# A change to a kernel

A Trainium2 kernel in raw Bass. Each change is traced through the code before it is run; then its result is given, and at the end why.

## The inputs

From the reference program:

~~~python
kernel_name = 'mk_flamingo_gated_d1_seqx_r4_378b94'
~~~

The reference program's inputs, by name, type and shape:

~~~text
x: float32 [16, 256, 256]
ctx_1024: float32 [16, 256, 256]
g_xattn: float32 [1]
g_ffn: float32 [1]
L0_xattn_gamma_media: float32 [256]
L0_xattn_beta_media: float32 [256]
L0_xattn_gamma_lat: float32 [256]
L0_xattn_beta_lat: float32 [256]
L0_xattn_Wq: float32 [256, 1024]
L0_xattn_bq: float32 [1024]
L0_xattn_Wkv: float32 [256, 2048]
L0_xattn_bkv: float32 [2048]
L0_xattn_Wo: float32 [1024, 256]
L0_xattn_bo: float32 [256]
L0_ffn_Wg: float32 [256, 8]
L0_ffn_bg: float32 [8]
L0_ffn_W1: float32 [8, 256, 1024]
L0_ffn_b1: float32 [8, 1024]
L0_ffn_W2: float32 [8, 1024, 256]
L0_ffn_b2: float32 [8, 256]
~~~

## The kernel

This version passes the check below. Parts that the changes do not touch are left out, as marked.

~~~python
from contextlib import ExitStack
import concourse.bass as bass
from concourse import mybir
F32 = mybir.dt.float32
F32R = mybir.dt.float32r
I32 = mybir.dt.int32
U32 = mybir.dt.uint32
ALU = mybir.AluOpType
ACT = mybir.ActivationFunctionType
AX_X = mybir.AxisListType.X
P = 128
B, T, D = 16, 256, 256
H, DH = 8, 128
INNER = H * DH
KEYS = 2 * T
E, F, TOP = 8, 1024, 2
# ... lines 17 to 19 left out
KD = D // P
TT = T // P
JT = KEYS // P
STEPS = B * H
TOKENS = B * T
TOK_TILES = TOKENS // P
PAIRS = TOKENS * TOP
SUB = 2
TILE = SUB * P
# ... lines 29 to 38 stand in the diff
LISTS = E * LIST_TILES + LATE_SUB
HALF = INNER // 2
FT = F // P
PB = 2
PAIR_N = FT // PB
PAIR_W = PB * P
N_PAIRS = N_TILES * PAIR_N
N_RAW, N_PH, N_HS, N_HT, N_XT, N_XG, N_YO = 2, 3, 2, 3, 2, 2, 2
N_W1S = PAIR_N
LAG = 2
LEAD = 2
# ... lines 50 to 56 left out
E_STEP = 5
W_STEP = 6
# ... lines 59 to 66 stand in the diff
    for i in range(STEPS + 2):
        units = []
# ... lines 69 to 85 left out
    after = [(kind, B - 1) for kind in "tgr"]
# ... lines 87 to 89 left out
        self.eng, self.sem, self.n = eng, sem, 0
    def mark(self, instruction):
        self.n += 1
        instruction.then_inc(self.sem, 1)
    def wait(self):
        self.eng.wait_ge(self.sem, self.n)
# ... lines 96 to 100 left out
def build(nc, A):
    before, steps, after = plan_units()
    order = before + [u for s in steps for u in s] + after
    number = {u: n for n, u in enumerate(order)}
# ... lines 105 to 108 left out
    with ExitStack() as top:
        def sem(name):
            return top.enter_context(nc.semaphore(name))
        def alloc(stack, name, shape, dt=F32):
            return stack.enter_context(nc.sbuf_tensor(name, shape, dt))
# ... lines 114 to 116 left out
        ident = alloc(top, "ident", [P, P])
        iota8 = alloc(top, "iota8", [P, E])
        lane = alloc(top, "lane", [P, 1])
        lists = dict(
            ids=alloc(top, "ids", [P, TOK_TILES]),
# ... lines 122 to 127 stand in the diff
            slot=alloc(top, "slot", [P, N_SUB], I32),
            wcol=alloc(top, "wcol", [P, N_SUB]),
            wjunk=alloc(top, "wjunk", [P, E]),
            warm=alloc(top, "warm", [P, E]),
# ... lines 132 to 138 stand in the diff
            begin=alloc(top, "begin", [P, E + 1]),
        )
# ... lines 141 to 143 left out
        with ExitStack() as second:
            w2_raw = alloc(second, "w2_raw", [P, E, FT, D])
        with ExitStack() as third:
            work = dict(
# ... lines 148 to 160 stand in the diff
            work.update(
                yo=[alloc(third, f"yo{i}", [P, SUB, D]) for i in range(N_YO)],
                b2=alloc(third, "b2", [P, E * D]),
            )
            w1_raw = {1: alloc(third, "w1_raw1", [P, KD, F])}
# ... lines 166 to 168 left out
            work.update(
                xg=[[alloc(third, f"xg{i}_{s}", [P, ROW]) for s in range(SUB)] for i in range(N_XG)],
# ... lines 171 to 174 left out
        dram = dict(
            xhat=nc.dram_tensor("xhat_rows", (TOKENS + P, ROW), F32, kind="Internal").ap(),
            lists=nc.dram_tensor("expert_lists", (LISTS, P), F32, kind="Internal").ap(),
        )
# ... lines 179 to 220 left out
def layer(nc, programs, A, sem, alloc, space, early, step, work, lists, ident, iota8, lane, dram,
# ... lines 222 to 226 left out
    with ExitStack() as ctx:
# ... lines 228 to 276 left out
        ones = late("ones", [P, P])
        start = late("start", [P, E])
        counts = late("counts", [P, 2, E, TT])
        total = late("total", [P, E])
# ... lines 281 to 283 left out
        by_place = late("by_place", [P, E, E])
        tiles_i = late("tiles_i", [P, E], I32)
        tiles = late("tiles", [P, E])
        length = late("length", [P, E + 1])
        end = late("end", [P, E + 1])
        zero = late("zero", [P, E + 1])
        offset = late("offset", [P, E + 1])
# ... lines 291 to 303 left out
        rs_a = sb("rs_a", [P, 4])
# ... lines 305 to 316 stand in the diff
                return banks.enter_context(nc.psum_tensor(name, [P, 512], F32))
# ... lines 318 to 329 left out
        order = before + [u for s in steps for u in s] + after
# ... lines 331 to 354 left out
        s_pthi, s_ptlo = sem("pt_hi"), sem("pt_lo")
# ... lines 356 to 361 left out
        s_x2st = [sem(f"x2_stored{i}") for i in range(2)]
        s_rowst = [sem(f"rows_stored{i}") for i in range(2)]
        s_pad, s_listed, s_row = sem("padding_rows"), sem("listed"), sem("row_ready")
        s_padz, s_chosen, s_place, s_routing = sem("padding_zero"), sem("chosen"), sem("places"), sem("routing_consts")
        s_dve, s_pool = sem("dve_self"), sem("pool_self")
        s_early, s_early_names, s_early_token = sem("home_known"), sem("early_names_in"), sem("early_tokens")
        s_w1 = [sem(f"w1_in{i}") for i in range(N_RAW)]
        s_w2 = [sem(f"w2_in{i}") for i in range(E)]
        s_b1, s_b2, s_home_b2 = sem("b1_in"), sem("b2_in"), sem("home_b2_in")
        s_g = [sem(f"gathered{i}") for i in range(N_XG)]
# ... lines 372 to 406 stand in the diff
        def wait_read(eng, unit):
            eng.wait_ge(s_aread if unit[0] in "zt" else s_read, read_number[unit] + 1)
# ... lines 409 to 438 left out
        def _(sp):
# ... lines 440 to 484 left out
            def load_w2(at):
                e = read_int(sp, order_i, at, E - 1)
                sp.dma_start(w2_raw[:, at, :, :],
                             A["L0_ffn_W2"][bass.ds(e, 1), :, :].rearrange("o (g p) d -> p (o g) d", p=P))\
                    .then_inc(s_w2[at], 16)
            def load_w1(t):
                e = expert_of(sp, t)
                sp.dma_start(w1_raw[w1_at(t)[0]][:, :, :],
                             A["L0_ffn_W1"][bass.ds(e, 1), :, :].rearrange("o (k p) f -> p (o k) f", p=P))\
                    .then_inc(s_w1[w1_at(t)[0]], 16)
# ... lines 495 to 505 stand in the diff
                load_w2(1)
            for b in range(B):
# ... lines 508 to 521 stand in the diff
                    load(b + 3)
# ... lines 523 to 536 stand in the diff
        def _(pool):
            own = Later(pool, s_pool)
            pool.memset(ident[:, :], 0.0).then_inc(s_ident0, 1)
# ... lines 540 to 590 left out
            def routing_constants():
# ... lines 592 to 595 left out
                pool.memset(ones[:, :], 1.0).then_inc(s_routing, 1)
# ... lines 597 to 599 left out
                own.wait()
                pool.affine_select(out=below[:, :], in_=below[:, :], compare_op=ALU.is_gt, fill=0.0,
                                   base=0, pattern=[[1, P]], channel_multiplier=-1).then_inc(s_routing, 1)
            def list_tokens(b):
# ... lines 604 to 610 stand in the diff
                        pool.indirect_dma_start(
                            out=dram["lists"].rearrange("l (p o) -> (l p) o", o=1),
                            out_offset=bass.IndirectOffsetOnAxis(ap=place[:, q:q + 1].bitcast(U32), axis=0),
                            in_=ids[:, TT * b + t:TT * b + t + 1], in_offset=None,
                        ).then_inc(s_listed, 16)
            def split_kv(c):
                wait_read(pool, ("z", (c, KD - 1)))
                if c >= 2:
                    pool.wait_ge(s_full, number["q", H * (c - 1) - 1] + 1)
# ... lines 620 to 631 left out
            def gather(t, s):
                if t >= N_XG:
                    pool.wait_ge(s_px, t - N_XG + 1)
                    pool.wait_ge(s_w, SUB * (t - N_XG + 1))
                u = SUB * t + s
                source = dram["xhat"][0:EARLY_B * T, :] if t < EARLY else dram["xhat"]
                pool.indirect_dma_start(
                    out=xg[t % N_XG][s][:, :], out_offset=None, in_=source,
                    in_offset=bass.IndirectOffsetOnAxis(ap=token[:, u:u + 1].bitcast(U32), axis=0),
                ).then_inc(s_g[t % N_XG], 16)
            def scatter(t, s):
                u = SUB * t + s
                pool.wait_ge(s_yo, u + 1)
                if u:
                    pool.wait_ge(s_add, 16 * u)
                else:
                    for i in range(2):
                        pool.wait_ge(s_x2st[i], 16 * (B // 2))
                pool.indirect_dma_start(
# ... lines 651 to 664 stand in the diff
            routing_constants()
            prepare_a(1)
            for i in range(STEPS + 2):
# ... lines 668 to 680 left out
                if i == GATHER_STEP:
                    pool.wait_ge(s_early_token, 1)
                    for k in range(2):
                        pool.wait_ge(s_rowst[k], 16 * (EARLY_B // 2))
                if GATHER_STEP <= i < GATHER_STEP + N_XG:
                    for s in range(SUB):
                        gather(i - GATHER_STEP, s)
# ... lines 688 to 716 stand in the diff
        def _(act):
# ... lines 718 to 752 left out
            def hi_x(t):
                act.wait_ge(s_px, t + 1)
                if t >= N_XT:
                    act.wait_ge(s_ph, PAIR_N * (t - N_XT + 1))
# ... lines 757 to 763 stand in the diff
            def w1_hi(n):
                t, j = divmod(n, PAIR_N)
                buffer, filled = w1_at(t)
                act.wait_ge(s_w1[buffer], 16 * filled)
                if n >= N_W1S:
                    act.wait_ge(s_ph, n - N_W1S + 1)
                act.activation(w1s[n % N_W1S][0][:, :, :], w1_raw[buffer][:, :, j * PAIR_W:(j + 1) * PAIR_W],
                               ACT.Copy).then_inc(s_w1hi, 1)
            def silu(n, e):
                j = n % PAIR_N
                act.wait_ge(s_ph, n + 1)
                if n >= N_HS:
                    act.wait_ge(s_hlo, n - N_HS + 1)
                for g in range(PB):
                    last = act.activation(hs[n % N_HS][:, g, :], ph[n % N_PH][:, g * TILE:(g + 1) * TILE], ACT.Silu,
                                          bias=b1t[:, bass.ds(e * FT + (PB * j + g), 1)])
                last.then_inc(s_silu, 1)
            def hi_h(n):
                act.wait_ge(s_silu, n + 1)
                if n >= N_HT:
                    act.wait_ge(s_l2, n - N_HT + 1)
                act.activation(ht[n % N_HT][0][:, :, :], hs[n % N_HS][:, :, :], ACT.Copy).then_inc(s_hhi, 1)
# ... lines 786 to 797 left out
            for i in range(STEPS + 2):
                units = [u for u in steps[i] if u in hi_number]
                if 1 <= i <= STEPS:
                    for t in range(2):
                        act.wait_ge(s_turn, 2 * (i - 1) + t + 1)
# ... lines 803 to 809 stand in the diff
                if i < STEPS:
                    exp(i, 0)
                    exp(i, 1)
# ... lines 813 to 851 stand in the diff
                while piece < w2_by(n):
                    w2_hi(piece)
                    piece += 1
        @program("tensor")
        def _(pe):
            def unit(kind, at):
# ... lines 858 to 928 left out
            def out_proj(n):
                b, h = n // H, n % H
                wait_read(pe, ("o", n))
                if h == 0 and b:
                    pe.wait_ge(s_projr, b)
                for t in range(TT):
                    last = product(pe, proj[:, t * D:(t + 1) * D], [s[:, t * P:(t + 1) * P] for s in ot[n % 2]],
                                   [s[:, h, :] for s in wo], h == 0 and t == 0, h == H - 1,
                                   skip_group_check=True)
                if h == H - 1:
                    last.then_inc(s_proj, 1)
            def turn_x(t):
                pe.wait_ge(s_g[t % N_XG], 16 * SUB * (t // N_XG + 1))
                if t >= 3:
                    pe.wait_ge(s_xlo, t - 1)
                for k in range(KD):
                    for s in range(SUB):
                        last = pe.transpose(turned_bank(t)[:, (k * SUB + s) * P:(k * SUB + s + 1) * P],
                                            xg[t % N_XG][s][:, k * P:(k + 1) * P], ident[:, :])
                last.then_inc(s_px, 1)
            def hidden(n):
# ... lines 950 to 955 left out
                for g in range(PB):
                    for k in range(KD):
                        last = product(pe, ph[n % N_PH][:, g * TILE:(g + 1) * TILE],
                                       [s[:, k, g * P:(g + 1) * P] for s in w1s[n % N_W1S]],
                                       [s[:, k, :] for s in xt[t % N_XT]], k == 0, k == KD - 1)
                last.then_inc(s_ph, 1)
# ... lines 962 to 979 stand in the diff
                        last = product(pe, py[t % 2][:, s * D:(s + 1) * D],
                                       [h[:, g, s * P:(s + 1) * P] for h in ht[n % N_HT]], right,
                                       j == 0 and g == 0 and s == 0, j == PAIR_N - 1 and g == PB - 1,
                                       skip_group_check=True)
# ... lines 984 to 994 stand in the diff
                    weights_split(pe, u[0])
                unit(*u)
            for i in range(STEPS + 2):
                if i == 1:
# ... lines 999 to 1041 stand in the diff
            def moments(name, tiles, mv, done, used, turn, at=0):
                dve.wait_ge(used, turn)
                for n, t in enumerate(tiles, at):
                    own.mark(dve.bn_stats(stats[name][:, n, :], t))
                own.wait()
# ... lines 1047 to 1160 left out
            def maximum(n):
# ... lines 1162 to 1164 left out
                own.wait()
                dve.tensor_scalar(nbias[:, n % 2, :], smax[:, n % 2, :], -SCALE, None, ALU.mult).then_inc(s_max, 1)
            def reciprocal_sum(n):
                dve.wait_ge(s_exp, TT * (n + 1))
                dve.reciprocal(rsum[:, n % 2, :], ssum[:, n % 2, :]).then_inc(s_rsum, 1)
            def find_home():
# ... lines 1171 to 1193 stand in the diff
                    own.wait()
                own.wait()
# ... lines 1196 to 1200 left out
                                     ALU.logical_shift_right))
                do(dve.tensor_copy(tiles[:, :], tiles_i[:, :]))
# ... lines 1203 to 1209 stand in the diff
                own.mark(dve.tensor_tensor(jump[:, :], offset[:, 1:E + 1], offset[:, 0:E], ALU.subtract))
                do(dve.tensor_scalar(gone[:, :], end[:, 0:E], lane[:, 0:1], None, ALU.is_le))
                own.mark(dve.scalar_tensor_tensor(out=by_place[:, 0, 0:E], in0=gone[:, :], scalar=1.0, in1=jump[:, :],
                                                  op0=ALU.mult, op1=ALU.mult, accum_out=skipped[:, :]))
                do(dve.scalar_tensor_tensor(out=by_place[:, 1, 0:E - 1], in0=gone[:, 0:E - 1], scalar=1.0,
                                            in1=gone[:, 0:E - 1], op0=ALU.mult, op1=ALU.mult,
# ... lines 1216 to 1241 stand in the diff
                dve.tensor_tensor(lo[:, :, :], turned_bank(t)[:, :].rearrange("p (k t) -> p k t", k=KD),
                                  hi[:, :, :].bitcast(F32), ALU.subtract).then_inc(s_xlo, 1)
            def w1_lo(n):
                t, j = divmod(n, PAIR_N)
                dve.wait_ge(s_w1hi, w1_number(n) + 1)
                hi, lo = w1s[n % N_W1S]
# ... lines 1248 to 1254 stand in the diff
                dve.wait_ge(s_hhi, n + 1)
                hi, lo = ht[n % N_HT]
                dve.tensor_tensor(lo[:, :, :], hs[n % N_HS][:, :, :], hi[:, :, :].bitcast(F32), ALU.subtract)\
                    .then_inc(s_hlo, 1)
            def take_weights(t):
                dve.wait_ge(s_g[t % N_XG], 16 * SUB * (t // N_XG + 1))
                for s in range(SUB):
# ... lines 1262 to 1280 stand in the diff
                    dve.wait_ge(s_add, 16 * SUB * (t - N_YO + 1))
                dve.tensor_tensor(yo[t % N_YO][:, :, :], py[t % 2][:, :].rearrange("p (s d) -> p s d", s=SUB),
                                  bias.unsqueeze(1).to_broadcast([P, SUB, D]), ALU.add).then_inc(s_pyr, 1)
# ... lines 1284 to 1310 left out
            for i in range(STEPS + 2):
# ... lines 1312 to 1314 left out
                if 1 <= i <= STEPS:
                    for t in range(2):
                        dve.wait_ge(s_pthi, 2 * (i - 1) + t + 1)
                        dve.tensor_tensor(pt[1][:, 2 * t:2 * t + 2, :],
# ... lines 1319 to 1324 stand in the diff
                if i < STEPS:
# ... lines 1326 to 1337 left out
                            part(b - 1)
# ... lines 1339 to 1388 stand in the diff
_INS = ['x', 'ctx_1024', 'g_xattn', 'g_ffn', 'L0_xattn_gamma_media', 'L0_xattn_beta_media', 'L0_xattn_gamma_lat',
# ... lines 1390 to 1405 left out
~~~

## The check

Each version is built for the chip and then run in the instruction-level simulator with its race detector on. The run must end, and the outputs must be finite and agree with the reference within bounds. A version can fail by a data race, a semaphore race, a deadlock, NaN or inf, wrong values, a read of memory that it has not written, or a refusal by the build. The simulator fills memory that was never written with NaN and refuses most reads of bytes that still belong to an earlier tile.

## Change 1, to the kernel above

~~~diff
--- before.py
+++ after.py
@@ -29,10 +29,12 @@
 N_TILES = (PAIRS + E * (TILE - 1)) // TILE
 N_SUB = N_TILES * SUB
 ROW = D + E
-EARLY = 3
+HOME_TILES = (3, 2)
+EARLY = sum(HOME_TILES)
 EARLY_B = 14
-HOME_TILES = EARLY + 1
-assert EARLY_B * T * TOP // E > EARLY * TILE
+assert EARLY_B * T * TOP // E > HOME_TILES[0] * TILE
+assert -(-EARLY_B * T * (TOP - 1) // (E - 1)) >= HOME_TILES[1] * TILE
+HOME_SUB = [n * SUB for n in HOME_TILES]
 EARLY_SUB = EARLY * SUB
 LATE_SUB = N_SUB - EARLY_SUB
 LIST_TILES = TOKENS // P
@@ -59,8 +61,9 @@
 L_STEP = 7
 HOME_STEP = EARLY_B * H + H
 GATHER_STEP = HOME_STEP + 2
-W1_STEP = HOME_STEP + 3
-W2_STEPS = {STEPS - 3: (0, 1), STEPS - 2: (2, 3), STEPS - 1: (4, 5), STEPS: (6, 7)}
+W1_STEP = HOME_STEP + 2
+W2_STEPS = {STEPS - 1: (0, 1), STEPS: (2, 3)}
+NAMES_PAIR = 14
 def plan_units():
     before = [("z", (0, k)) for k in range(KD)] + [("k", 0), ("q", 0)] + [("v", (0, w)) for w in range(JT)]
     steps = []
@@ -122,6 +125,7 @@
             place=alloc(top, "place", [P, TOP * TT], I32),
             row=alloc(top, "row", [P, 1], I32),
             rowslot=alloc(top, "rowslot", [P, 1]),
+            rowexp=alloc(top, "rowexp", [P, 1]),
             token=alloc(top, "token", [P, N_SUB], I32),
             early_names=alloc(top, "early_names", [P, EARLY_SUB]),
             expert=alloc(top, "expert", [P, N_SUB], I32),
@@ -132,7 +136,7 @@
             b1t=alloc(top, "b1t", [P, E * FT]),
             most=alloc(top, "most", [P, 8]),
             most_at=alloc(top, "most_at", [P, 8], U32),
-            home=alloc(top, "home", [P, 1]),
+            home=alloc(top, "home", [P, 2]),
             order_f=alloc(top, "order_f", [P, E]),
             order_i=alloc(top, "order_i", [P, E], I32),
             is_place=alloc(top, "is_place", [P, E, E]),
@@ -148,13 +152,11 @@
                 w2=[alloc(third, f"w2_{s}", [P, E, FT, D], F32R) for s in ("lo", "hi")][::-1],
                 hs=[alloc(third, f"hs{i}", [P, PB, TILE]) for i in range(N_HS)],
                 names=alloc(third, "names", [P, P]),
-                home_b2=alloc(third, "home_b2", [P, D]),
-                slotf=alloc(third, "slotf", [P, LATE_SUB]),
-                slotm=alloc(third, "slotm", [P, LATE_SUB]),
+                home_b2=alloc(third, "home_b2", [P, 2, D]),
                 expf=alloc(third, "expf", [P, LATE_SUB]),
-                diag=alloc(third, "diag", [P, LATE_SUB]),
+                diag=alloc(third, "diag", [P, 2, LATE_SUB]),
             )
-            used = 4 * (P + D + 4 * LATE_SUB)
+            used = 4 * P + 8 * D + -(-4 * LATE_SUB // 32) * 32 + -(-8 * LATE_SUB // 32) * 32
             space(third, "unused_ot", 4 * NARROW - used)
             ht = {i: [alloc(third, f"ht{i}_{s}", [P, PB, TILE], F32R) for s in pair] for i in range(1, N_HT)}
             xt = {1: [alloc(third, f"xt1_{s}", [P, KD, TILE], F32R) for s in pair]}
@@ -305,12 +307,12 @@
         rs_b = sb("rs_b", [P, TT])
         pad_ids = sb("pad_ids", [P, P])
         x2, rows = [x2_0, x2_1], [rows0, rows1]
-        (ids, place, row, rowslot, token, early_names, expert, slot, wcol, wjunk, warm, b1t, most, most_at, home, order_f,
+        (ids, place, row, rowslot, rowexp, token, early_names, expert, slot, wcol, wjunk, warm, b1t, most, most_at, home, order_f,
          order_i, is_place, begin) = (lists[n] for n in (
-             "ids", "place", "row", "rowslot", "token", "early_names", "expert", "slot", "wcol", "wjunk", "warm", "b1t",
+             "ids", "place", "row", "rowslot", "rowexp", "token", "early_names", "expert", "slot", "wcol", "wjunk", "warm", "b1t",
              "most", "most_at", "home", "order_f", "order_i", "is_place", "begin"))
-        (w2, hs, names, home_b2, slotf, slotm, expf, diag, ht, xt, yo, b2, w1_raw, xg, w1s, w2_raw) = (
-            work[n] for n in ("w2", "hs", "names", "home_b2", "slotf", "slotm", "expf", "diag", "ht", "xt", "yo", "b2",
+        (w2, hs, names, home_b2, expf, diag, ht, xt, yo, b2, w1_raw, xg, w1s, w2_raw) = (
+            work[n] for n in ("w2", "hs", "names", "home_b2", "expf", "diag", "ht", "xt", "yo", "b2",
                               "w1_raw", "xg", "w1s", "w2_raw"))
         with ExitStack() as banks:
             def bank(name):
@@ -372,35 +374,40 @@
         s_diag, s_names, s_turned, s_token, s_tables = (
             sem("row_slots"), sem("names_in"), sem("names_turned"), sem("token_ready"), sem("tables"))
         s_w1hi, s_w1lo = sem("w1_hi"), sem("w1_lo")
-        s_w2hi, s_w2lo, s_w2hi_pool, s_w2lo_pool = sem("w2_hi"), sem("w2_lo"), sem("w2_hi_pool"), sem("w2_lo_pool")
+        s_w2hi, s_w2lo = sem("w2_hi"), sem("w2_lo")
         s_px, s_xhi, s_xlo = sem("x_turned"), sem("xt_hi"), sem("xt_lo")
         s_ph, s_silu, s_hhi, s_hlo = sem("hidden"), sem("hidden_act"), sem("ht_hi"), sem("ht_lo")
         s_l2, s_pyr, s_w, s_yo, s_add = sem("y_pair"), sem("y_read"), sem("w_ready"), sem("y_out"), sem("added")
         s_warm = sem("table_warm")
-        N_HOME_READY = 3
-        N_BEGIN = 5
+        N_HOME_READY = 4
         N_TABLES = 3
-        POOL_PLACE = 2
-        W2_ORDER = [1, 0] + [s for s in range(2, E) if s != POOL_PLACE]
-        HOME_W2 = W2_ORDER.index(0) * PAIR_N
-        W2_PIECES = len(W2_ORDER) * PAIR_N
-        W2_BEFORE = 2 * PAIR_N
+        W2_PIECES = E * PAIR_N
+        W2_BEFORE = PAIR_N
         def w2_by(n):
-            return W2_BEFORE + min(W2_PIECES - W2_BEFORE, n + max(0, n - 6))
+            return W2_BEFORE + min(W2_PIECES - W2_BEFORE, n + max(0, n - 12))
         def w2_piece(at, j):
             blocks = slice(PB * j, PB * (j + 1))
             return w2_raw[:, at, blocks, :], w2[0][:, at, blocks, :], w2[1][:, at, blocks, :]
         def w1_at(t):
-            if t < HOME_TILES:
+            if t < HOME_TILES[0]:
                 return 0, 1
-            i, k = (t - HOME_TILES) % N_RAW, (t - HOME_TILES) // N_RAW
-            return i, k + 1 + (i == 0)
+            if t < EARLY:
+                return 0, 2
+            i, k = (t - EARLY) % N_RAW, (t - EARLY) // N_RAW
+            return i, k + 1 + (2 if i == 0 else 0)
         def w1_number(n):
-            return n % PAIR_N if n < HOME_TILES * PAIR_N else n - (HOME_TILES - 1) * PAIR_N
+            t, j = divmod(n, PAIR_N)
+            if t < EARLY:
+                return j + (PAIR_N if t >= HOME_TILES[0] else 0)
+            return n - (EARLY - 2) * PAIR_N
+        def splits_w1(n):
+            return n < N_PAIRS and (n // PAIR_N == HOME_TILES[0] or n // PAIR_N >= EARLY)
+        def home_of(t):
+            return int(t >= HOME_TILES[0])
         def read_int(eng, tensor, column, top):
             return eng.value_load(tensor[0:1, column:column + 1], min_val=0, max_val=top)
         def expert_of(eng, t):
-            return read_int(eng, order_i, 0, E - 1) if t < HOME_TILES else read_int(eng, expert, SUB * t, E - 1)
+            return read_int(eng, order_i, home_of(t), E - 1) if t < EARLY else read_int(eng, expert, SUB * t, E - 1)
         N_ROUTING = 5
         N_PAD = 2 + -(-LISTS // P)
         N_AFFINE, N_BIAS, N_SMALL = 4, 3, 4
@@ -495,11 +502,12 @@
             def load_home():
                 sp.wait_ge(s_early, N_HOME_READY)
                 sp.wait_ge(s_listed, 16 * TOP * TT * EARLY_B)
-                e = read_int(sp, order_i, 0, E - 1)
+                by_expert = dram["lists"][0:E * LIST_TILES, :].rearrange("(e l) p -> e l p", e=E)
                 with nc.allow_non_contiguous_dma(reason="tokens on the partitions"):
-                    sp.dma_start(early_names[:, :], dram["lists"][0:E * LIST_TILES, :]
-                                 .rearrange("(e l) p -> e l p", e=E)[bass.ds(e, 1), 0:EARLY_SUB, :]
-                                 .rearrange("o l p -> p (o l)")).then_inc(s_early_names, 16)
+                    for i, n in enumerate(HOME_SUB):
+                        e = read_int(sp, order_i, i, E - 1)
+                        sp.dma_start(early_names[:, i * HOME_SUB[0]:i * HOME_SUB[0] + n],
+                                     by_expert[bass.ds(e, 1), 0:n, :].rearrange("o l p -> p (o l)"))                            .then_inc(s_early_names, 16)
                 load_w1(0)
                 sp.wait_ge(s_kvt, B)
                 load_w2(0)
@@ -508,14 +516,17 @@
                 if b == EARLY_B:
                     load_home()
                 if b == B - 1:
+                    sp.wait_ge(s_w1lo, PAIR_N)
+                    load_w1(HOME_TILES[0])
                     for kind in "kqv":
                         sp.wait_ge(s_full, max(number[u] for u in number if u[0] == kind) + 1)
                     for at in range(2, E):
                         load_w2(at)
                     sp.wait_ge(s_proj, B)
-                    e = read_int(sp, order_i, 0, E - 1)
-                    sp.dma_start(home_b2[:, :], A["L0_ffn_b2"][bass.ds(e, 1), :].rearrange("o d -> (o d)")
-                                 .partition_broadcast(P)).then_inc(s_home_b2, 16)
+                    for i in range(2):
+                        e = read_int(sp, order_i, i, E - 1)
+                        sp.dma_start(home_b2[:, i, :], A["L0_ffn_b2"][bass.ds(e, 1), :].rearrange("o d -> (o d)")
+                                     .partition_broadcast(P)).then_inc(s_home_b2, 16)
                 sp.wait_ge(s_x2, b + 1)
                 sp.dma_start(ov[b], x2[b % 2][:, :, :]).then_inc(s_x2st[b % 2], 16)
                 if b + 3 < B:
@@ -523,14 +534,14 @@
                 sp.wait_ge(s_rows, b + 1)
                 sp.dma_start(rv[b], rows[b % 2][:, :, :]).then_inc(s_rowst[b % 2], 16)
             sp.wait_ge(s_tables, N_TABLES)
-            sp.wait_ge(s_w1lo, PAIR_N)
-            load_w1(HOME_TILES)
+            sp.wait_ge(s_w1lo, 2 * PAIR_N)
+            load_w1(EARLY)
             for i in range(2):
                 sp.wait_ge(s_x2st[i], 16 * (B // 2))
                 sp.wait_ge(s_rowst[i], 16 * (B // 2))
-            load_w1(HOME_TILES + 1)
+            load_w1(EARLY + 1)
             sp.dma_start(b2[:, :], A["L0_ffn_b2"].rearrange("e d -> (e d)").partition_broadcast(P)).then_inc(s_b2, 16)
-            for t in range(HOME_TILES + N_RAW, N_TILES):
+            for t in range(EARLY + N_RAW, N_TILES):
                 sp.wait_ge(s_w1lo, w1_number(PAIR_N * (t - N_RAW)) + PAIR_N)
                 load_w1(t)
         @program("gpsimd")
@@ -604,7 +615,7 @@
                 pool.wait_ge(s_place, b + 1)
                 pool.wait_ge(s_pad, 16 * N_PAD)
                 if b >= EARLY_B:
-                    pool.wait_ge(s_early_names, 16)
+                    pool.wait_ge(s_early_names, 32)
                 for k in range(TOP):
                     for t in range(TT):
                         q = k * TT + t
@@ -651,14 +662,6 @@
                     out=A["out"], out_offset=bass.IndirectOffsetOnAxis(ap=token[:, u:u + 1].bitcast(U32), axis=0),
                     in_=yo[t % N_YO][:, s, :], in_offset=None, compute_op=ALU.add,
                 ).then_inc(s_add, 16)
-            def split_w2():
-                pool.wait_ge(s_w2[POOL_PLACE], 16)
-                pool.wait_ge(s_ptlo, 2 * STEPS)
-                for j in range(PAIR_N):
-                    raw, hi, lo = w2_piece(POOL_PLACE, j)
-                    pool.tensor_copy(hi, raw).then_inc(s_w2hi_pool, 1)
-                    pool.wait_ge(s_w2hi_pool, j + 1)
-                    pool.tensor_tensor(lo, raw, hi.bitcast(F32), ALU.subtract).then_inc(s_w2lo_pool, 1)
             prepare_a(0)
             prepare_b(0)
             lo_weights(pool, "pool", "v")
@@ -688,29 +691,25 @@
             for s in range(SUB):
                 gather(2, s)
             norm_rows(B - 1)
-            split_w2()
-            list_tokens(B - 1)
-            scatter(0, 0)
-            pool.wait_ge(s_row, 1)
-            pool.wait_ge(s_listed, 16 * TOP * TT * B)
-            pool.indirect_dma_start(
-                out=names[0:LATE_SUB, 0:P], out_offset=None, in_=dram["lists"],
-                in_offset=bass.IndirectOffsetOnAxis(ap=row[0:LATE_SUB, :].bitcast(U32), axis=0),
-            ).then_inc(s_names, 16)
-            scatter(0, 1)
-            pool.wait_ge(s_rowst[1], 16 * (B // 2))
-            pool.wait_ge(s_token, 1)
-            for s in range(SUB):
-                gather(EARLY, s)
-            scatter(1, 0)
-            for s in range(SUB):
-                gather(EARLY + 1, s)
-            for t in range(EARLY, N_TILES + 1):
-                scatter(t - 2, 1)
+            for t in range(1, N_TILES + 1):
+                if t >= 2:
+                    scatter(t - 2, 1)
+                if t + N_XG == EARLY:
+                    pool.wait_ge(s_rowst[1], 16 * (B // 2))
+                    pool.wait_ge(s_token, 1)
                 if t + N_XG < N_TILES:
                     for s in range(SUB):
                         gather(t + N_XG, s)
+                if t == 2:
+                    pool.wait_ge(s_row, 1)
+                    pool.wait_ge(s_listed, 16 * TOP * TT * B)
+                    pool.indirect_dma_start(
+                        out=names[0:LATE_SUB, 0:P], out_offset=None, in_=dram["lists"],
+                        in_offset=bass.IndirectOffsetOnAxis(ap=row[0:LATE_SUB, :].bitcast(U32), axis=0),
+                    ).then_inc(s_names, 16)
                 scatter(t - 1, 0)
+                if t == 1:
+                    list_tokens(B - 1)
             scatter(N_TILES - 1, 1)
             pool.wait_ge(s_add, 16 * N_SUB)
         @program("scalar")
@@ -757,7 +756,7 @@
                 act.activation(xt[t % N_XT][0][:, :, :], turned_bank(t)[:, :].rearrange("p (k t) -> p k t", k=KD),
                                ACT.Copy).then_inc(s_xhi, 1)
             def w2_hi(q):
-                at, j = W2_ORDER[q // PAIR_N], q % PAIR_N
+                at, j = divmod(q, PAIR_N)
                 raw, hi, _ = w2_piece(at, j)
                 act.wait_ge(s_w2[at], 16)
                 act.activation(hi, raw, ACT.Copy).then_inc(s_w2hi, 1)
@@ -803,7 +802,8 @@
                         act.activation(pt[0][:, 2 * t:2 * t + 2, :],
                                        turn[t][:, :].rearrange("p (j i) -> p j i", j=2), ACT.Copy).then_inc(s_pthi, 1)
                 if i == STEPS:
-                    act.activation(warm[:, :], iota8[:, :], ACT.Silu).then_inc(s_warm, 1)
+                    silu(0, e)
+                    hi_h(0)
                 for u in units:
                     if u[0] == "k":
                         hi_part(*u)
@@ -813,39 +813,40 @@
                 for u in units:
                     if u[0] != "k":
                         hi_part(*u)
+                if W1_STEP <= i < W1_STEP + PAIR_N:
+                    w1_hi(i - W1_STEP)
                 for u in steps[i]:
                     if u[0] in "zt":
                         read_unit(*u)
                 if i % H == E_STEP and 1 <= i // H < B:
                     exp_gap(i // H - 1)
-                if W1_STEP <= i < W1_STEP + PAIR_N:
-                    w1_hi(i - W1_STEP)
+                if i == STEPS - 1:
+                    hi_x(0)
+                    e = expert_of(act, 0)
+                    act.wait_ge(s_b1, 16 * E)
+                    act.wait_ge(s_x2st[0], 16 * (B // 2))
+                    act.wait_ge(s_rowst[0], 16 * (B // 2))
+                    act.activation(warm[:, :], iota8[:, :], ACT.Silu).then_inc(s_warm, 1)
                 for q in W2_STEPS.get(i, ()):
                     w2_hi(q)
-                if i == STEPS - 1:
-                    hi_x(0)
-            e = expert_of(act, 0)
-            act.wait_ge(s_b1, 16 * E)
-            act.wait_ge(s_x2st[0], 16 * (B // 2))
-            act.wait_ge(s_rowst[0], 16 * (B // 2))
             piece = W2_BEFORE
-            for n in range(N_PAIRS):
+            for n in range(1, N_PAIRS):
                 t, j = divmod(n, PAIR_N)
-                if t >= HOME_TILES and j == 0:
+                if (t == HOME_TILES[0] or t >= EARLY) and j == 0:
                     e = expert_of(act, t)
-                if n + LEAD >= HOME_TILES * PAIR_N and n + LEAD < N_PAIRS:
+                if splits_w1(n + LEAD):
                     w1_hi(n + LEAD)
-                if n == 1:
+                if n == 2:
                     hi_x(1)
-                if n == EARLY * PAIR_N:
+                if n == EARLY * PAIR_N - 1:
                     hi_x(EARLY)
                 if j == 2 and t >= 1 and t + 1 < N_TILES and t + 1 != EARLY:
                     hi_x(t + 1)
-                if n == 3:
+                if n == 4:
                     read_unit("t", B - 1)
                 silu(n, e)
                 hi_h(n)
-                if n == 4:
+                if n == 6:
                     exp_gap(B - 1)
                     act.wait_ge(s_warm, 1)
                     act.activation(warm[:, :], iota8[:, :], ACT.Silu).then_inc(s_warm, 1)
@@ -962,18 +963,17 @@
             def out(n, at):
                 t, j = divmod(n, PAIR_N)
                 pe.wait_ge(s_hlo, n + 1)
-                if n == 0:
-                    pe.wait_ge(s_w2lo, HOME_W2 + PAIR_N)
-                if n == HOME_TILES * PAIR_N:
+                if n in (0, HOME_TILES[0] * PAIR_N):
+                    pe.wait_ge(s_w2lo, (home_of(t) + 1) * PAIR_N)
+                if n == (EARLY + 1) * PAIR_N:
                     pe.wait_ge(s_w2lo, W2_PIECES)
-                    pe.wait_ge(s_w2lo_pool, PAIR_N)
                 if n == PAIR_N:
                     pe.wait_ge(s_projr, B)
                 if j == 0 and t >= 2:
                     pe.wait_ge(s_pyr, t - 1)
                 for g in range(PB):
-                    if t < HOME_TILES:
-                        right = [s[:, 0, PB * j + g, :] for s in w2]
+                    if t < EARLY:
+                        right = [s[:, home_of(t), PB * j + g, :] for s in w2]
                     else:
                         right = [s[:, bass.ds(at, 1), PB * j + g, :].rearrange("p o d -> p (o d)") for s in w2]
                     for s in range(SUB):
@@ -984,11 +984,11 @@
                 last.then_inc(s_l2, 1)
             def turn_names():
                 pe.wait_ge(s_names, 16)
-                pe.wait_ge(s_diag, 1)
+                pe.wait_ge(s_diag, 2)
                 pe.transpose(routing[:, 0:LATE_SUB], names[0:LATE_SUB, 0:P], ident[0:LATE_SUB, 0:LATE_SUB])\
                     .then_inc(s_turned, 1)
-                pe.matmul(routing[:, P:P + LATE_SUB], ones[0:LATE_SUB, :], diag[0:LATE_SUB, 0:LATE_SUB],
-                          start=True, stop=True).then_inc(s_turned, 1)
+                pe.matmul(routing[:, P:P + 2 * LATE_SUB], ones[0:LATE_SUB, :],
+                          diag[0:LATE_SUB, :, :].rearrange("p c r -> p (c r)"), start=True, stop=True)                    .then_inc(s_turned, 1)
             pe.wait_ge(s_ident, 1)
             for u in before:
                 if u[0] != "z":
@@ -999,43 +999,48 @@
                     weights_split(pe, "o")
                 if i < STEPS:
                     scores(i)
+                if i == STEPS:
+                    hidden(0)
                 if 1 <= i <= STEPS:
                     turn_probs(i - 1)
+                if STEPS - 1 <= i <= STEPS:
+                    out_proj(i - 2)
+                if i == STEPS - 1:
+                    wait_read(pe, order[number["o", STEPS - 1] - 2])
+                    turn_x(0)
                 if i == STEPS:
-                    hidden(0)
+                    hidden(1)
                 for u in steps[i]:
                     if u[0] in "kqov":
                         unit(*u)
-                if 2 <= i <= STEPS + 1:
+                if i == STEPS:
+                    hidden(2)
+                if 2 <= i < STEPS - 1 or i == STEPS + 1:
                     out_proj(i - 2)
                 for u in steps[i]:
                     if u[0] in "ztgr":
                         unit(*u)
-                if i == STEPS - 1:
-                    turn_x(0)
-            at = {t: 0 for t in range(HOME_TILES)}
-            for n in range(1, N_PAIRS + LAG):
+            turn_x(1)
+            out(0, 0)
+            at = {t: None for t in range(EARLY)}
+            for n in range(3, N_PAIRS + LAG):
                 t, j = divmod(n, PAIR_N)
                 if n < N_PAIRS:
-                    if t >= HOME_TILES and j == 0:
+                    if t >= EARLY and j == 0:
                         at[t] = read_int(pe, slot, SUB * t, E - 1)
-                    if j == 1 and t + 1 < N_TILES and t + 1 != EARLY:
+                    if (j == 1 and t + 1 < N_TILES and t + 1 != EARLY) or n == EARLY * PAIR_N - 1:
                         turn_x(t + 1)
-                    if n == EARLY * PAIR_N:
-                        out(n - 2, at[t - 1])
-                        turn_x(EARLY)
-                        out(n - 1, at[t - 1])
                     hidden(n)
-                if n == 3:
+                if n == 4:
                     unit("t", B - 1)
-                if n == EARLY * PAIR_N - 1:
+                if n == 7:
+                    unit("r", B - 1)
+                if n == NAMES_PAIR:
                     turn_names()
-                if n >= LAG and n - LAG not in (EARLY * PAIR_N - 2, EARLY * PAIR_N - 1):
+                if n >= LAG:
                     out(n - LAG, at[(n - LAG) // PAIR_N])
-                if n == 3:
+                if n == 4:
                     unit("g", B - 1)
-                if n == 4:
-                    unit("r", B - 1)
         @program("vector")
         def _(dve):
             own = Later(dve, s_dve)
@@ -1171,23 +1176,28 @@
                 def do(instruction):
                     own.mark(instruction)
                     own.wait()
-                do(dve.scalar_tensor_tensor(out=total[:, :], in0=iota8[:, :], scalar=-float(LIST_TILES * P),
+                do(dve.scalar_tensor_tensor(out=total[:, :], in0=iota8[:, :], scalar=-float(LIST_TILES * P) - 1 / 16,
                                             in1=start[:, :], op0=ALU.mult, op1=ALU.add))
                 do(dve.max(most[:, :], total[:, :]))
                 do(dve.max_index(most_at[:, :], most[:, :], total[:, :]))
-                dve.tensor_copy(home[:, :], most_at[:, 0:1]).then_inc(s_early, 1)
+                dve.tensor_copy(home[:, :], most_at[:, 0:2]).then_inc(s_early, 1)
                 dve.wait_ge(s_early, 1)
-                do(dve.tensor_scalar(total[:, :], iota8[:, :], 1.0, None, ALU.subtract))
-                do(dve.scalar_tensor_tensor(out=order_f[:, :], in0=total[:, :], scalar=home[:, 0:1], in1=total[:, :],
+                own.mark(dve.tensor_tensor(end[:, 0:1], home[:, 0:1], home[:, 1:2], ALU.min))
+                own.mark(dve.tensor_tensor(end[:, 1:2], home[:, 0:1], home[:, 1:2], ALU.max))
+                do(dve.tensor_scalar(total[:, :], iota8[:, :], 2.0, None, ALU.subtract))
+                do(dve.scalar_tensor_tensor(out=offset[:, 0:E], in0=total[:, :], scalar=end[:, 0:1], in1=total[:, :],
                                             op0=ALU.is_ge, op1=ALU.add))
-                dve.tensor_copy(order_f[:, 0:1], home[:, :]).then_inc(s_early, 1)
+                do(dve.scalar_tensor_tensor(out=order_f[:, :], in0=offset[:, 0:E], scalar=end[:, 1:2],
+                                            in1=offset[:, 0:E], op0=ALU.is_ge, op1=ALU.add))
+                dve.tensor_copy(order_f[:, 0:2], home[:, :]).then_inc(s_early, 1)
                 dve.wait_ge(s_early, 2)
                 dve.tensor_copy(order_i[:, :], order_f[:, :]).then_inc(s_early, 1)
-                own.mark(dve.tensor_tensor(is_place[:, :, :], iota8[:, :].unsqueeze(1).to_broadcast([P, E, E]),
-                                           order_f[:, :].unsqueeze(2).to_broadcast([P, E, E]), ALU.is_equal))
+                dve.tensor_tensor(is_place[:, :, :], iota8[:, :].unsqueeze(1).to_broadcast([P, E, E]),
+                                  order_f[:, :].unsqueeze(2).to_broadcast([P, E, E]), ALU.is_equal).then_inc(s_early, 1)
                 own.mark(dve.memset(begin[:, E:E + 1], float(E * LIST_TILES)))
                 do(dve.tensor_scalar(begin[:, 0:E], order_f[:, :], float(LIST_TILES), None, ALU.mult))
-                own.mark(dve.tensor_scalar(begin[:, 0:1], begin[:, 0:1], float(EARLY_SUB), None, ALU.add))
+                for i, n in enumerate(HOME_SUB):
+                    own.mark(dve.tensor_scalar(begin[:, i:i + 1], begin[:, i:i + 1], float(n), None, ALU.add))
             def find_rows():
                 def do(instruction):
                     own.mark(instruction)
@@ -1203,7 +1213,9 @@
                 do(dve.scalar_tensor_tensor(out=tiles[:, :], in0=order_f[:, :], scalar=-float(LIST_TILES // SUB),
                                             in1=tiles[:, :], op0=ALU.mult, op1=ALU.add))
                 do(dve.tensor_scalar(length[:, 0:E], tiles[:, :], float(SUB), None, ALU.mult))
-                do(dve.tensor_scalar(length[:, 0:1], length[:, 0:1], float(EARLY_SUB), None, ALU.subtract))
+                for i, n in enumerate(HOME_SUB):
+                    own.mark(dve.tensor_scalar(length[:, i:i + 1], length[:, i:i + 1], float(n), None, ALU.subtract))
+                own.wait()
                 do(dve.tensor_tensor_scan(end[:, :], length[:, :], zero[:, :], 0.0, ALU.add, ALU.add))
                 do(dve.tensor_tensor(offset[:, :], begin[:, :], length[:, :], ALU.add))
                 do(dve.tensor_tensor(offset[:, :], offset[:, :], end[:, :], ALU.subtract))
@@ -1216,26 +1228,20 @@
                                             accum_out=rowslot[:, :]))
                 dve.scalar_tensor_tensor(out=row[:, :], in0=skipped[:, :], scalar=offset[:, 0:1], in1=lane[:, :],
                                          op0=ALU.add, op1=ALU.add).then_inc(s_row, 1)
-                dve.tensor_scalar(diag[0:LATE_SUB, :], ident[0:LATE_SUB, 0:LATE_SUB], rowslot[0:LATE_SUB, 0:1], None,
-                                  ALU.mult).then_inc(s_diag, 1)
+                do(dve.scalar_tensor_tensor(out=by_place[:, 2, 0:E], in0=iota8[:, :], scalar=rowslot[:, 0:1],
+                                            in1=order_f[:, :], op0=ALU.is_equal, op1=ALU.mult,
+                                            accum_out=rowexp[:, :]))
+                for i, of_row in enumerate((rowslot, rowexp)):
+                    dve.tensor_scalar(diag[0:LATE_SUB, i, :], ident[0:LATE_SUB, 0:LATE_SUB], of_row[0:LATE_SUB, 0:1],
+                                      None, ALU.mult).then_inc(s_diag, 1)
             def take_tokens():
                 dve.wait_ge(s_turned, 2)
                 dve.tensor_copy(token[:, EARLY_SUB:N_SUB], routing[:, 0:LATE_SUB]).then_inc(s_token, 1)
             def fill_tables():
-                def do(instruction):
-                    own.mark(instruction)
-                    own.wait()
-                dve.tensor_copy(slot[:, EARLY_SUB:N_SUB], routing[:, P:P + LATE_SUB]).then_inc(s_tables, 1)
-                do(dve.tensor_copy(slotf[:, :], routing[:, P:P + LATE_SUB]))
-                do(dve.tensor_scalar(slotm[:, :], slotf[:, :], 1.0, None, ALU.subtract))
-                do(dve.scalar_tensor_tensor(out=expf[:, :], in0=slotm[:, :], scalar=home[:, 0:1], in1=slotm[:, :],
-                                            op0=ALU.is_ge, op1=ALU.add))
-                do(dve.tensor_scalar(slotf[:, :], slotf[:, :], 0.0, None, ALU.is_equal))
-                do(dve.scalar_tensor_tensor(out=slotm[:, :], in0=slotf[:, :], scalar=home[:, 0:1], in1=slotf[:, :],
-                                            op0=ALU.mult, op1=ALU.add))
-                dve.tensor_tensor(expf[:, :], expf[:, :], slotm[:, :], ALU.add).then_inc(s_tables, 1)
-                dve.wait_ge(s_tables, 2)
-                dve.tensor_copy(expert[:, EARLY_SUB:N_SUB], expf[:, :]).then_inc(s_tables, 1)
+                places, experts = (routing[:, P + i * LATE_SUB:P + (i + 1) * LATE_SUB] for i in range(2))
+                dve.tensor_copy(expert[:, EARLY_SUB:N_SUB], experts).then_inc(s_tables, 1)
+                dve.tensor_copy(slot[:, EARLY_SUB:N_SUB], places).then_inc(s_tables, 1)
+                dve.tensor_copy(expf[:, :], experts).then_inc(s_tables, 1)
             def lo_x(t):
                 dve.wait_ge(s_xhi, t + 1)
                 hi, lo = xt[t % N_XT]
@@ -1248,7 +1254,7 @@
                 dve.tensor_tensor(lo[:, :, :], w1_raw[w1_at(t)[0]][:, :, j * PAIR_W:(j + 1) * PAIR_W],
                                   hi[:, :, :].bitcast(F32), ALU.subtract).then_inc(s_w1lo, 1)
             def w2_lo(q):
-                raw, hi, lo = w2_piece(W2_ORDER[q // PAIR_N], q % PAIR_N)
+                raw, hi, lo = w2_piece(*divmod(q, PAIR_N))
                 dve.wait_ge(s_w2hi, q + 1)
                 dve.tensor_tensor(lo, raw, hi.bitcast(F32), ALU.subtract).then_inc(s_w2lo, 1)
             def lo_h(n):
@@ -1262,19 +1268,20 @@
                     u = SUB * t + s
                     if u:
                         dve.wait_ge(s_w, u)
-                    mine = home[:, 0:1] if t < EARLY else expf[:, u - EARLY_SUB:u - EARLY_SUB + 1]
+                    i = home_of(t)
+                    mine = home[:, i:i + 1] if t < EARLY else expf[:, u - EARLY_SUB:u - EARLY_SUB + 1]
                     dve.scalar_tensor_tensor(out=wjunk[:, :], in0=iota8[:, :], scalar=mine,
                                              in1=xg[t % N_XG][s][:, D:ROW], op0=ALU.is_equal, op1=ALU.mult,
                                              accum_out=wcol[:, u:u + 1]).then_inc(s_w, 1)
             def finish(t):
                 dve.wait_ge(s_l2, PAIR_N * (t + 1))
-                if t < HOME_TILES:
+                if t < EARLY:
                     if t == 0:
-                        dve.wait_ge(s_home_b2, 16)
-                    bias = home_b2[:, :]
+                        dve.wait_ge(s_home_b2, 32)
+                    bias = home_b2[:, home_of(t), :]
                 else:
                     e = expert_of(dve, t)
-                    if t == HOME_TILES:
+                    if t == EARLY:
                         dve.wait_ge(s_b2, 16)
                     bias = b2[:, bass.ds(e * D, D)]
                 if t >= N_YO:
@@ -1319,6 +1326,8 @@
                                           turn[t][:, :].rearrange("p (j i) -> p j i", j=2),
                                           pt[0][:, 2 * t:2 * t + 2, :].bitcast(F32), ALU.subtract)\
                             .then_inc(s_ptlo, 1)
+                if i == STEPS:
+                    lo_h(0)
                 for u in steps[i]:
                     if u[0] in "kq":
                         read_unit(*u)
@@ -1339,50 +1348,47 @@
                 if i == HOME_STEP:
                     find_home()
                 if i == GATHER_STEP - 1:
-                    dve.wait_ge(s_early_names, 16)
+                    dve.wait_ge(s_early_names, 32)
                     dve.tensor_copy(token[:, 0:EARLY_SUB], early_names[:, :]).then_inc(s_early_token, 1)
                 if W1_STEP <= i < W1_STEP + PAIR_N:
                     w1_lo(i - W1_STEP)
+                if i == STEPS - 1:
+                    lo_x(0)
                 for q in W2_STEPS.get(i, ()):
                     w2_lo(q)
                 if i == STEPS - 1:
-                    lo_x(0)
                     take_weights(0)
-            lo_h(0)
+                    take_weights(1)
             residual(B - 1)
+            lo_h(1)
             piece = W2_BEFORE
-            for n in range(1, N_PAIRS + PAIR_N):
+            for n in range(2, N_PAIRS + PAIR_N):
                 t, j = divmod(n, PAIR_N)
-                if n + LEAD >= HOME_TILES * PAIR_N and n + LEAD < N_PAIRS:
+                if splits_w1(n + LEAD):
                     w1_lo(n + LEAD)
-                if n == 4:
+                if n == 2:
+                    lo_x(1)
+                if (j == 2 and t >= 1 and t + 1 < N_TILES and t + 1 != EARLY) or n == EARLY * PAIR_N - 1:
+                    lo_x(t + 1)
+                    take_weights(t + 1)
+                if n == 7:
                     read_unit("r", B - 1)
                     find_places(B - 1)
-                if n == 1:
-                    lo_x(1)
-                if n == EARLY * PAIR_N - 1:
+                if n == NAMES_PAIR:
                     take_tokens()
-                if n == EARLY * PAIR_N:
-                    fill_tables()
-                    lo_x(EARLY)
-                    take_weights(EARLY)
-                if j == 2 and t >= 1 and t + 1 < N_TILES and t + 1 != EARLY:
-                    lo_x(t + 1)
-                    take_weights(t + 1)
                 if n < N_PAIRS:
                     lo_h(n)
-                if n == 1:
-                    take_weights(1)
-                if n == 3:
+                if n == 4:
                     read_unit("g", B - 1)
                     largest(B - 1)
                     choose(B - 1)
-                if n == 5:
+                if n == 8:
                     find_rows()
+                    weigh(B - 1)
+                if n == NAMES_PAIR:
+                    fill_tables()
                 if j == 2 and t >= 1:
                     finish(t - 1)
-                if n == 6:
-                    weigh(B - 1)
                 while piece < w2_by(n):
                     w2_lo(piece)
                     piece += 1
~~~

### Trace

1. The diff, in order.
 - Constants: `HOME_TILES` becomes (3, 2), `EARLY` 5, `W1_STEP` one earlier, `W2_STEPS` shortened, `NAMES_PAIR` 14.
 - Allocations: `rowexp` added, `home` [P,2], `home_b2` [P,2,D], `diag` [P,2,LATE_SUB]; `slotf` and `slotm` go.
 - Maps: `w2_by`, `w1_at`, `w1_number`, `splits_w1`, `home_of`, `expert_of`. The pool's w2 semaphores go.
 - SP: two name DMAs, a second home W1, two `home_b2` DMAs, shifted late loads.
 - Pool: `split_w2` removed, tail loop rewritten.
 - ACT: `silu(0)` and `hi_h(0)` in step STEPS, waits moved to STEPS-1.
 - PE: `turn_x(0)`, `hidden(0..2)`, `out_proj`, `turn_names` and tail units moved.
 - DVE: two homes, expert column by `rowexp`, shorter `fill_tables`, moved tail calls.

2. Numbers. PAIRS = 8192 and TILE = 256, so N_TILES = 10232 // 256 = 39, N_SUB 78, EARLY_SUB 10, LATE_SUB 68, PAIR_N 4, N_PAIRS 156, STEPS 128. The asserts give 896 > 768 and ceil(3584/7) = 512 >= 512. The largest expert holds at least 896 names after 14 batches. It holds at most 3584 (one per token), so the second holds at least 512. Early lists are therefore full.

3. Space. `names` 512, `home_b2` 2048, `expf` 272 padded to 288, `diag` 544: 3392 bytes, which `used` equals. `NARROW` is left out, so the remainder cannot be formed.

4. `find_home`. The score is count - e/16; near 32768 an fp32 step is 1/512, so 1/16 survives and ties vanish. `most_at[:, 0:2]` holds two distinct experts. With homes 2 and 5, places 2..7 start as 0..5; adding one at >= 2, then one at >= 5, gives 0,1,3,4,6,7. Each dependent op has an `own.wait` or `s_early` wait between. SP waits for all four `s_early` increments.

5. Names. Columns 0:6 and 6:10 are filled by two DMAs on one semaphore. Could a wait pass halfway? Both waits ask for 32, the full sum. The Trainium skill's DMA page says only the full increment means landed, and nobody waits for 16. `home_b2` likewise waits for 32. Its write follows `s_proj` B, as before.

6. W1. Raw buffer 0 receives home 0 (16), home 1 (32), tile 5 (48); `w1_at(5)` = (0, 3). The second load waits `s_w1lo` 4, the third 8. `w1_number`: tile 3 gives 4..7, n=20 gives 8. Splits for 12..15 run at loop n=10..13, and `w1_hi(12)` waits `s_ph` 9, after `hidden(8)`, the last user of slot 0. Tile 7 waits 8+4 = 12. All agree.

7. W2. The order is now 0..7, 32 pieces. Four are done in steps 127 and 128, the same steps in which place 0 was split before. `w2_by(8)` = 12, `w2_by(20)` = 4+20+8 = 32. `out(0)` waits 4, `out(12)` waits 8, `out(24)` waits 32. What about `out(20..23)`, tile 5, with a dynamic place? Place 0 has at least 896 names, four tiles, of which three are early, so its remaining tile comes first and `at` is 0. Those pieces were awaited by `out(0)`. Pieces 30 and 31 may be written meanwhile, but they are in place 7. The bytes actually read do not overlap.

8. Late tables. `rowexp` sums (iota8 == rowslot) * order_f, the expert of that place; `rowslot` was finished by `do`. The matmul has K=68, N=136, columns 128..263 of the 512-column bank, and `s_diag` is awaited to 2. Are `slot` and `expert` ordered with their first readers? DVE writes them at n=14. PE reads at n=20 after `out(17)` waited for `lo_h(17)`; ACT's `silu(19)` waits `s_hlo` 18. VectorE is strict FIFO.

9. `expf` has lost its explicit self-wait. Its first reader is `take_weights(5)` at n=19. `finish(3)` at n=18 waits `s_l2` 16, which needs `out(15)`, thus `lo_h(15)`, issued after the copy. The DRAIN warning concerns adjacent ops with no semaphore; here a round trip through PE stands between.

10. Pool tail, tested for a cycle. t=1: gather(3) needs `s_px` 2 and `s_w` 4, both available; scatter(0,0) needs `finish(0)` at DVE n=6; `list_tokens(15)` needs `find_places` at n=7. t=2: gather(4) needs `s_w` 6, set at n=6; the names gather needs `s_row` at n=8. t=3: scatter(1,1) needs `finish(1)` at n=10, then `s_token` at n=14. PE's `turn_names` at n=14 needs names and `s_diag` 2, which DVE raises in `find_rows` at n=8. `turn_x(4)` at n=13 needs gather(4), issued before names. `turn_x(5)` at n=19 needs gather(5). `finish(2)` at n=14 needs scatter(0), already issued. No cycle. Last trip: `finish(38)` at n=158, then scatter(38).

11. STEPS transition. `turn_x(0)` now precedes the units of step 127 and waits for `order[number["o", 127] - 2]`. If that unit were in step 127 it would hang. Those lines are left out; if step 127 holds only `o126`, it lies earlier. PE at 128: `hidden(0)` waits the x split of step 127, ACT's `silu(0)` waits `hidden(0)`, and DVE's `lo_h(0)` waits ACT. Nothing before them on PE needs them. The x2/row store waits now stand in step 127, before `silu(0)` and `hi_h(0)`, so `ht[0]` keeps them.

12. Banks. `hidden(1)` follows `turn_probs(127)`, which needs the last exps; `hidden(2)` follows unit `o127`, which needs the probability splits. The first suits a score bank, though the bank map is left out. `g` at n=4 now stands directly before `turn_x(2)` at n=5, with no printed wait for the read of `g`. Whether they share a bank rests on left-out lines; the `routing` bank may hold `g`. `t` at n=4 now comes after `hidden(4)`, which needs x split 1.

13. `weigh(15)` at n=8 needs `exp_gap` at ACT n=6, which needs `largest` at n=4. Its row store is awaited through `s_rowst[1]` before gather(5). Padding: LISTS = 324, still three blocks, and the largest row index is at most 323.

14. No fault is established. The riskiest new access is tile 5's dynamic read of w2 while late pieces are written; `out(0)`'s wait on `s_w2lo` plus place 0's guaranteed fourth tile closes it. The hidden bank map around `turn_x(0)` and `turn_x(2)` is the remaining doubt. The forecast is a pass.

Verdict before the run: it passes the check (chance of passing: 70 in 100).

### Result

The version passed the check. It also gave the right result on a Trainium2 chip.

## Why change 1 passed

A near version failed with a data race:

~~~text
RaceCondition: Single-core race (core 0)
READ(w1_raw0) without proper synchronization with prior op WRITE(w1_raw0) that updates w1_in0 to 32, but this READ only waited on w1_in0 >= 16. The prior op is SDMA packets on HWDGE queue of SP (qSPDynamicHW) engines 0,1,2,3,4,5,6,7,8,9,10,11,12,13,14,15 (#100 on engine 0).
[cut]
~~~

From that version to this one:

~~~diff
--- before.py
+++ after.py
@@ -402,5 +402,5 @@
             return n - (EARLY - 2) * PAIR_N
         def splits_w1(n):
-            return n < N_PAIRS and n // PAIR_N in [0, HOME_TILES[0]] + list(range(EARLY, N_TILES))
+            return n < N_PAIRS and (n // PAIR_N == HOME_TILES[0] or n // PAIR_N >= EARLY)
         def home_of(t):
             return int(t >= HOME_TILES[0])
~~~

The easy place to break is raw W1 buffer 0, which now holds home expert 0, then home expert 1, then tile 5's expert (`s_w1[0]` at 16, 32, 48). The second load waits only `sp.wait_ge(s_w1lo, PAIR_N)`, meaning the four splits of home 0 made from `W1_STEP` on. No later instruction may therefore read the buffer as tile 0.

ACT's tail loop starts at n=1, so it asks `splits_w1(3)`. Here 3 // 4 = 0 is neither `HOME_TILES[0]` nor >= 5, so no split is issued. The first tail split is pair 12, which waits 32.

The near version also listed tile 0. At n=1 ACT issued `w1_hi(3)` a second time. `w1_at(0)` is (0, 1), so that read of `w1_raw0` waited only 16, while SP's second load writes the buffer and raises the semaphore to 32. This is exactly the message's pair. DVE's loop starts at n=2 and asks from pair 4 on, so only ACT repeated a split.

The deciding rule, from the message and the code: a read must wait for the latest fill that can be in flight, and a refill is safe only if every old compute reader precedes its gate. The earlier kernel's `n + LEAD >= HOME_TILES * PAIR_N` excluded all home tiles.

The trace in hindsight. Step 6 decided the case: it followed buffer 0 through 16, 32 and 48, the `s_w1lo` gates 4 and 8, and the splits from pair 12. Its "All agree" did not cover the head of ACT's loop, where n=1 gives pair 3, the very place where the near version broke. Step 3 could not form the remainder because of left-out `NARROW`; the build's acceptance settles the space. Step 11's place of the awaited unit and step 12's bank map rested on left-out lines. The pass settles both for the simulator, and the chip run gave the right result, without showing the map.

To carry over. When a refilled buffer gains another fill and a look-ahead loop decides by a predicate which splits to issue, evaluate the predicate at each engine's first trip. A piece already split before the loop must not be issued again after the refill's gate has opened.
